# A change to a kernel

A Trainium2 kernel in raw Bass. Each change is traced through the code before it is run; then its result is given, and at the end why.

## The kernel

This version passes the check below.

~~~python
from contextlib import ExitStack
import numpy as np
import concourse.bass as bass
from concourse import mybir
ACT = mybir.ActivationFunctionType
ALU = mybir.AluOpType
F32 = mybir.dt.float32
F32R = mybir.dt.float32r
I32 = mybir.dt.int32
P = 128
NUM_TABLES = 26
F = NUM_TABLES + 1
LOOKED_UP = (8, 12, 17, 19, 20, 22, 24, 26)
GATHERED = [f for f in range(1, F) if f not in LOOKED_UP]
GROUP = 4
PARTS = 2
def evenly_spaced(features, most):
    runs = []
    for f in features:
        run = runs[-1] if runs else []
        if run and len(run) < most and (len(run) == 1 or f - run[-1] == run[-1] - run[-2]):
            run.append(f)
        else:
            runs.append([f])
    return runs
GROUPS = evenly_spaced(GATHERED, GROUP)
NG = len(GROUPS)
NL = len(LOOKED_UP)
SET = NL // 2
assert NL % 4 == 0
PLACES = []
for k in range(2):
    n, copies = SET * k, []
    for run in evenly_spaced(LOOKED_UP[SET * k:SET * (k + 1)], SET):
        copies.append((n, run))
        n += len(run)
    PLACES.append(copies)
NPLACES = sum(len(copies) for copies in PLACES)
QUAD = 32
NQUAD = P // QUAD
HALVES = 2
PER_QUAD = P // HALVES // NQUAD
PAIR = 2 * P
WIDE = 2 * PAIR
SLOTS = 4
RUNS = 3
RUN = -(-WIDE // RUNS)
assert RUNS * RUN == WIDE + 1
CHUNKS = 3
TRIPLES = []
ZROWS = 0
for t in range(0, F - 1, CHUNKS):
    TRIPLES.append((t, t + 1, ZROWS, F - 1 - t))
    ZROWS += F - 1 - t
assert ZROWS <= P
LAST_PACKS = {"sp": [x for n, x in enumerate(TRIPLES) if n % 3 < 2],
              "pool": [x for n, x in enumerate(TRIPLES) if n % 3 == 2]}
def tower(nc, bottomT, ids, ids_looked, tables, W1, b1, W2, b2, W3, out):
    B = bottomT.shape[1]
    TILES = B // P
    NPAIR_TILES = B // PAIR
    NWIDE = B // WIDE
    assert B % WIDE == 0
    H1, H2 = W1.shape[1], W2.shape[1]
    M1, M2 = H1 // P, H2 // P
    chunk_rows = [ZROWS] * CHUNKS + [P]
    NPAIRS = F * (F - 1) // 2
    V = tables[LOOKED_UP[0] - 1].shape[0]
    VCHUNKS = -(-V // P)
    VROWS = V // VCHUNKS
    assert VROWS * VCHUNKS == V and all(tables[f - 1].shape[0] == V for f in LOOKED_UP)
    HALF_CHUNKS = VCHUNKS // 2
    SMALL_SLOTS = F * PAIR // (VCHUNKS * P)
    STAGED_ROWS = VCHUNKS * P // WIDE
    assert VCHUNKS % 2 == 0 and STAGED_ROWS * WIDE == VCHUNKS * P
    assert NL - STAGED_ROWS * (NL - SMALL_SLOTS) > 1
    PACKED = 16 * len(TRIPLES)
    with ExitStack() as ctx:
        def sb(name, shape, dt=F32):
            return ctx.enter_context(nc.sbuf_tensor(name, shape, dt))
        def sem(name):
            return ctx.enter_context(nc.semaphore(name))
        identity = sb("identity", [P, P])
        ids_all = sb("ids_all", [P, TILES, NUM_TABLES], I32)
        ids_now = sb("ids_now", [P, SLOTS, NUM_TABLES], I32)
        rows = [sb(f"rows{p}", [P, len(GATHERED), P]) for p in range(2)]
        embT = sb("embT", [P, PAIR, F])
        row_number_i = sb("row_number_i", [P, VCHUNKS], I32)
        row_number = sb("row_number", [P, VCHUNKS])
        ids_wide = sb("ids_wide", [P, SET, RUNS, RUN + 1], I32)
        onehot = [sb(f"onehot{b}", [P, HALF_CHUNKS, WIDE + 1], F32R) for b in range(2)]
        parts = sb("parts", [P, NL, PARTS, VCHUNKS, P], F32R)
        staged = sb("staged", [P, NL, WIDE])
        bottom = [sb(f"bottom{b}", [P, PAIR]) for b in range(2)]
        gram = sb("gram", [P, F, PAIR])
        in_gram = gram[0:VROWS].rearrange("p f s -> p (f s)")[:, 0:SMALL_SLOTS * VCHUNKS * P].rearrange(
            "p (n c d) -> p n c d", n=SMALL_SLOTS, c=VCHUNKS)
        def small(n):
            if n < SMALL_SLOTS:
                return in_gram[:, n]
            a = NL - STAGED_ROWS * (NL - n)
            return staged[0:VROWS, a:a + STAGED_ROWS, :].rearrange("p n (c d) -> p (n c) d", d=P)
        z = sb("z", [P, CHUNKS, PAIR])
        w1 = sb("w1", [P, CHUNKS + 1, H1])
        w2 = sb("w2", [P, M1, H2])
        w3 = sb("w3", [P, M2])
        bias1 = sb("bias1", [P, M1])
        bias2 = sb("bias2", [P, M2])
        h1 = sb("h1", [P, M1, PAIR])
        h2 = sb("h2", [P, M2, PAIR])
        y = sb("y", [1, PAIR])
        turned = [ctx.enter_context(nc.psum_tensor(f"turned{b}", [P, GROUP, P], F32)) for b in range(2)]
        gram_ps = [ctx.enter_context(nc.psum_tensor(f"gram_ps{h}", [P, PER_QUAD, F], F32)) for h in range(HALVES)]
        looked_ps = [ctx.enter_context(nc.psum_tensor(f"looked_ps{b}", [P, WIDE], F32)) for b in range(2)]
        mlp_ps = [ctx.enter_context(nc.psum_tensor(f"mlp_ps{b}", [P, 512], F32)) for b in range(2)]
        y_ps = mlp_ps[0][0:1, 0:PAIR]
        ids_loaded = sem("ids_loaded")
        bottom_loaded = sem("bottom_loaded")
        weights_loaded = sem("weights_loaded")
        identity_zero = sem("identity_zero")
        identity_ready = sem("identity_ready")
        first_ids_loaded = sem("first_ids_loaded")
        ids_staged = sem("ids_staged")
        tile_begun = sem("tile_begun")
        gathered = [[sem(f"gathered{p}_{g}") for g in range(NG)] for p in range(2)]
        group_turned = sem("group_turned")
        group_placed = sem("group_placed")
        bottom_placed = sem("bottom_placed")
        wide_loaded = [sem(f"wide_loaded{k}") for k in range(SET)]
        numbers_made = sem("numbers_made")
        numbers_ready = sem("numbers_ready")
        small_loaded = [sem(f"small_loaded{n}") for n in range(NL)]
        high_cast = sem("high_cast")
        low_cast = sem("low_cast")
        onehot_built = sem("onehot_built")
        looked_up = sem("looked_up")
        looked_staged = sem("looked_staged")
        lookup_placed = sem("lookup_placed")
        w1_zero = sem("w1_zero")
        gram_done = sem("gram_done")
        gram_moved = sem("gram_moved")
        last_moved = sem("last_moved")
        last_packed = {q: sem(f"last_packed_{q}") for q in LAST_PACKS}
        z_packed = sem("z_packed")
        h1_done = sem("h1_done")
        h1_ready = sem("h1_ready")
        h2_done = sem("h2_done")
        h2_ready = sem("h2_ready")
        y_done = sem("y_done")
        y_ready = sem("y_ready")
        y_stored = sem("y_stored")
        WEIGHT_LOADS = F - 1 + 1 + 4
        LAST = NPAIR_TILES - 1
        FIRST_BY_ACT = range(2)
        LATER_BY_ACT = range(2 + SET, NL)
        AHEAD = 2
        def halves_of(k):
            return [(n, half) for n in range(SET * k, SET * (k + 1)) for half in range(2)]
        def first_turns(n):
            p, slot = n // SET, n % SET
            return [(p, g) for g in range(NG) if 1 + g * (SET - 1) // NG == slot]
        block = ctx.enter_context(nc.Block())
        def move_gram_half(engine, copy, moved, i, p, h, quads):
            engine.wait_ge(gram_done, HALVES * (2 * i + p) + h + 1)
            for c in quads:
                s = P * p + (h * NQUAD + c) * PER_QUAD
                ins = copy(gram[0:F, :, s:s + PER_QUAD],
                           gram_ps[h][QUAD * c:QUAD * c + F, :, :].rearrange("f s g -> f g s"))
            ins.then_inc(moved, 1)
        def place_group(engine, copy, i, p, g):
            features = GROUPS[g]
            n = len(features)
            step = features[1] - features[0] if n > 1 else 1
            engine.wait_ge(group_turned, NG * (2 * i + p) + g + 1)
            copy(embT[:, P * p:P * p + P, features[0]:features[-1] + 1:step],
                 turned[(NG * p + g) % 2][:, 0:n, :].rearrange("p f s -> p s f")).then_inc(group_placed, 1)
        def pack_last(engine, queue):
            engine.wait_ge(h1_done, M1 * LAST)
            engine.wait_ge(last_moved, 2 * HALVES)
            for f, g, row, n in LAST_PACKS[queue]:
                engine.dma_start(z[row:row + n, :, P:PAIR], gram[g:g + n, f:f + CHUNKS, P:PAIR]
                                 ).then_inc(last_packed[queue], 16)
        def load_small(engine, n):
            engine.dma_start(small(n), tables[LOOKED_UP[n] - 1].rearrange("(p c) d -> p c d", p=VROWS)).then_inc(small_loaded[n], 16)
        @block.sync
        def _(sp):
            def load_wide(q, n, first=False):
                if not (first and n < SET):
                    sp.wait_ge(onehot_built, 2 * (NL * q + n - SET + 1))
                sp.dma_start(ids_wide[:, n % SET, :, 0:RUN],
                             ids_looked[0:1, bass.ds(RUNS * RUN * (NL * q + n), RUNS * RUN)]
                             .to_broadcast([P, RUNS * RUN]).rearrange("p (r c) -> p r c", r=RUNS)
                             ).then_inc(wide_loaded[n % SET], 16)
            def load_bottom(i, b):
                sp.dma_start(bottom[b][:], bottomT[:, bass.ds(PAIR * i, PAIR)]).then_inc(bottom_loaded, 16)
            sp.dma_start(ids_now[:], ids[0:SLOTS * P, :].rearrange("(t p) f -> p t f", p=P)
                         ).then_inc(first_ids_loaded, 16)
            for n in range(SET):
                load_wide(0, n, True)
                load_small(sp, len(FIRST_BY_ACT) + n)
            sp.dma_start(ids_all[:], ids.rearrange("(t p) f -> p t f", p=P)).then_inc(ids_loaded, 16)
            for b in range(2):
                load_bottom(b, b)
            for n in range(SET, NL):
                load_wide(0, n, True)
            sp.wait_ge(w1_zero, 1)
            w1_row = 0
            for f in range(F - 1):
                first_f, first_g, row, n = TRIPLES[f // CHUNKS]
                row += f + 1 - first_g
                n = F - 1 - f
                sp.dma_start(w1[row:row + n, f - first_f, :], W1[w1_row:w1_row + n, :]).then_inc(weights_loaded, 16)
                w1_row += n
            sp.dma_start(w1[:, CHUNKS, :], W1[NPAIRS:NPAIRS + P, :]).then_inc(weights_loaded, 16)
            for n in range(SET):
                load_wide(1, n)
            def pack(j, moved, at=0, width=PAIR, b=None, first=False):
                if not first:
                    sp.wait_ge(h1_done, M1 * j)
                    if b is not None:
                        load_bottom(j + 1, b)
                sp.wait_ge(gram_moved, HALVES * moved)
                for f, g, row, n in TRIPLES:
                    sp.dma_start(z[row:row + n, :, at:at + width],
                                 gram[g:g + n, f:f + CHUNKS, at:at + width]).then_inc(z_packed, 16)
            pack(0, 2, first=True)
            for n in range(SET, NL):
                load_wide(1, n)
            with sp.Fori(2, NWIDE) as q:
                for k in range(2):
                    j = 2 * q - 3 + k
                    pack(j, 2 * j + 2, b=k)
                    for n in range(SET * k, SET * (k + 1)):
                        load_wide(q, n)
            for j in range(LAST - 2, LAST):
                pack(j, 2 * j + 2, b=(j + 1) % 2)
            pack(LAST, TILES - 1, 0, P)
            pack_last(sp, "sp")
        @block.gpsimd
        def _(pool):
            pool.memset(identity[:], 0.0).then_inc(identity_zero, 1)
            pool.wait_ge(identity_zero, 1)
            pool.affine_select(out=identity[:], in_=identity[:], compare_op=ALU.not_equal, fill=1.0, base=0,
                               pattern=[[-1, P]], channel_multiplier=1).then_inc(identity_ready, 1)
            pool.iota(row_number_i[:], pattern=[[1, VCHUNKS]], base=0, channel_multiplier=VCHUNKS).then_inc(numbers_made, 1)
            pool.memset(w1[:, 0:CHUNKS, :], 0.0).then_inc(w1_zero, 1)
            def gather(i, p, slot, first=False):
                if first:
                    pool.wait_ge(first_ids_loaded, 16)
                else:
                    pool.wait_ge(group_turned, NG * (2 * i + p - 1))
                pool.sem_inc(tile_begun, 1)
                for g, features in enumerate(GROUPS):
                    for f in features:
                        pool.indirect_dma_start(
                            rows[p][:, GATHERED.index(f), :], None, tables[f - 1],
                            bass.IndirectOffsetOnAxis(ap=ids_now[:, slot, f - 1:f], axis=0),
                        ).then_inc(gathered[p][g], 16)
            for p in range(2):
                gather(0, p, p, True)
            for p in range(2):
                gather(1, p, 2 + p)
            with pool.Fori(1, NPAIR_TILES // 2) as d:
                for e in range(2):
                    for p in range(2):
                        i = 2 * d + e
                        pool.wait_ge(ids_staged, 2 * i + p - SLOTS + 1)
                        gather(i, p, 2 * e + p)
            pack_last(pool, "pool")
        @block.tensor
        def _(pe):
            def look_up(q, n, half, first=False):
                if first and half == 0:
                    pe.wait_ge(low_cast, n + 1)
                pe.wait_ge(onehot_built, 2 * (NL * q + n) + half + 1)
                if half == 0 and not (first and n < 2):
                    pe.wait_ge(looked_staged, NL * q + n - 1)
                for c in range(HALF_CHUNKS):
                    for part in range(PARTS):
                        mm = pe.matmul(looked_ps[n % 2][:], parts[0:VROWS, n, part, HALF_CHUNKS * half + c, :],
                                       onehot[half][0:VROWS, c, 0:WIDE], start=(half == 0 and c == 0 and part == 0),
                                       stop=(half == 1 and c == HALF_CHUNKS - 1 and part == PARTS - 1))
                mm.then_inc(looked_up, 1)
            def turn(i, p, g, first=False):
                b = (NG * p + g) % 2
                pe.wait_ge(gathered[p][g], 16 * len(GROUPS[g]) * (i + 1))
                if not (first and NG * p + g < 2):
                    pe.wait_ge(group_placed, NG * (2 * i + p) + g - 1)
                for k, f in enumerate(GROUPS[g]):
                    mm = pe.transpose(turned[b][:, k, :], rows[p][:, GATHERED.index(f), :], identity[:])
                mm.then_inc(group_turned, 1)
            def grams(i, p, h, first=False):
                pe.wait_ge(group_placed, NG * (2 * i + p + 1))
                pe.wait_ge(bottom_placed, i + 1)
                pe.wait_ge(lookup_placed, NPLACES * (i + 1))
                if not first:
                    pe.wait_ge(gram_moved, HALVES * (2 * i + p - 1) + h + 1)
                for q in range(PER_QUAD):
                    for c in range(NQUAD):
                        e = embT[:, P * p + (h * NQUAD + c) * PER_QUAD + q, :]
                        mm = pe.matmul(gram_ps[h][QUAD * c:QUAD * c + F, q, :], e, e, start=True, stop=True)
                mm.then_inc(gram_done, 1)
            def look_up_phase(i, q=None, k=None):
                halves = halves_of(k) if q is not None else []
                for m in range(max(len(halves), NG)):
                    if k == 0 and m < HALVES:
                        grams(i - 1, 1, m)
                    if m < len(halves):
                        look_up(q, *halves[m])
                    if k != 0 and m < HALVES:
                        grams(i - 1, 1, m)
                    if m < NG:
                        turn(i, 0, m)
            def mlp(j, b, width=PAIR, at=0, grams_of=None, turn_of=None, first=False, last=False):
                if last:
                    for q in LAST_PACKS:
                        pe.wait_ge(last_packed[q], 16 * len(LAST_PACKS[q]))
                else:
                    pe.wait_ge(z_packed, PACKED * (j + 1))
                for m in range(M1):
                    if m == 0 and not first:
                        pe.wait_ge(y_ready, j)
                    if m >= 2:
                        pe.wait_ge(h1_ready, M1 * j + m - 1)
                    for k, n in enumerate(chunk_rows):
                        x = z[0:n, k, at:at + width] if k < CHUNKS else bottom[b][:, at:at + width]
                        mm = pe.matmul(mlp_ps[m % 2][:, 0:width], w1[0:n, k, P * m:P * m + P], x,
                                       start=(k == 0), stop=(k == CHUNKS))
                    mm.then_inc(h1_done, 1)
                    if grams_of is not None and m < HALVES:
                        grams(grams_of, 0, m)
                    if turn_of is not None:
                        turn(turn_of, 1, m)
                for m in range(M2):
                    for k in range(M1):
                        if m == 0:
                            pe.wait_ge(h1_ready, M1 * j + max(k + 1, M1 - 1))
                        mm = pe.matmul(mlp_ps[m % 2][:, 0:width], w2[:, k, P * m:P * m + P], h1[:, k, 0:width],
                                       start=(k == 0), stop=(k == M1 - 1))
                    mm.then_inc(h2_done, 1)
                    if turn_of is not None:
                        for g in range(M1 + m, NG, M2):
                            turn(turn_of, 1, g)
                for k in range(M2):
                    pe.wait_ge(h2_ready, M2 * j + k + 1)
                    mm = pe.matmul(y_ps[:, 0:width], w3[:, k:k + 1], h2[:, k, 0:width], start=(k == 0), stop=(k == M2 - 1))
                mm.then_inc(y_done, 1)
            pe.wait_ge(identity_ready, 1)
            for n in range(NL):
                for half in range(2):
                    look_up(0, n, half, True)
                for p, g in first_turns(n):
                    turn(0, p, g, True)
            for h in range(HALVES):
                grams(0, 0, h, True)
            look_up_phase(1, 1, 0)
            pe.wait_ge(weights_loaded, 16 * WEIGHT_LOADS)
            mlp(0, 0, grams_of=1, turn_of=1, first=True)
            look_up_phase(2, 1, 1)
            mlp(1, 1, grams_of=2, turn_of=2)
            with pe.Fori(2, NWIDE) as q:
                for k in range(2):
                    i = 2 * q - 1 + k
                    look_up_phase(i, q, k)
                    mlp(i - 1, k, grams_of=i, turn_of=i)
            look_up_phase(LAST)
            for h in range(HALVES):
                grams(LAST, 0, h)
            mlp(LAST - 1, 0, turn_of=LAST)
            for h in range(HALVES):
                grams(LAST, 1, h)
            mlp(LAST, 1, P, 0)
            mlp(LAST + 1, 1, P, P, last=True)
        @block.vector
        def _(dve):
            def stage_ids(t, slot):
                dve.tensor_copy(ids_now[:, slot, :], ids_all[:, bass.ds(t, 1), :].rearrange("p a f -> p (a f)")).then_inc(ids_staged, 1)
            def build_onehot(q, n, half, first=False):
                dve.wait_ge(wide_loaded[n % SET], 16 * (2 * q + n // SET + 1))
                if not (first and n == 0):
                    dve.wait_ge(looked_up, 2 * (NL * q + n) + half - 1)
                for c in range(HALF_CHUNKS):
                    k = HALF_CHUNKS * half + c
                    ins = dve.tensor_scalar(onehot[half][:, c, :], ids_wide[:, n % SET, :, 0:RUN],
                                            row_number[:, k:k + 1], None, ALU.is_equal)
                ins.then_inc(onehot_built, 1)
            def place_bottom(i, b, first=False):
                dve.wait_ge(bottom_loaded, 16 * (i + 1))
                if not first:
                    dve.wait_ge(gram_done, 2 * HALVES * i)
                dve.tensor_copy(embT[:, :, 0], bottom[b][:]).then_inc(bottom_placed, 1)
            def place(i, p, g):
                if g == 0:
                    dve.wait_ge(gram_done, HALVES * (2 * i + p - 1))
                place_group(dve, dve.tensor_copy, i, p, g)
            def cast_low(n):
                dve.wait_ge(high_cast, n + 1)
                dve.tensor_tensor(parts[0:VROWS, n, 1], small(n), parts[0:VROWS, n, 0].bitcast(F32),
                                  ALU.subtract).then_inc(low_cast, 1)
            dve.wait_ge(numbers_made, 1)
            dve.tensor_copy(row_number[:], row_number_i[:]).then_inc(numbers_ready, 1)
            dve.wait_ge(numbers_ready, 1)
            for n in range(NL):
                build_onehot(0, n, 0, True)
                cast_low(n)
                build_onehot(0, n, 1, True)
                if n == SET:
                    place_bottom(0, 0, True)
            dve.wait_ge(ids_loaded, 16)
            dve.wait_ge(group_turned, 2 * NG)
            def turn_of_pair(i, b, q=None, k=None, stage=True):
                if stage:
                    for p in range(2):
                        stage_ids(2 * i + 2 + p, 2 * (1 - b) + p)
                halves = halves_of(k) if q is not None else []
                if k == 0:
                    for half in halves[0:AHEAD]:
                        build_onehot(q, *half)
                for m in range(max(len(halves), NG)):
                    if m + AHEAD < len(halves):
                        build_onehot(q, *halves[m + AHEAD])
                    if m < NG:
                        place(i, 0, m)
                place_bottom(i, b)
                for g in range(NG):
                    place(i, 1, g)
                    if k == 0 and 2 <= g < 2 + AHEAD:
                        build_onehot(q, *halves_of(1)[g - 2])
            turn_of_pair(1, 1, 1, 0)
            turn_of_pair(2, 0, 1, 1)
            with dve.Fori(2, NWIDE) as q:
                for k in range(2):
                    turn_of_pair(2 * q - 1 + k, 1 - k, q, k)
            turn_of_pair(LAST, 1, stage=False)
            for h in range(HALVES):
                move_gram_half(dve, dve.tensor_copy, last_moved, LAST, 1, h, range(NQUAD // 2, NQUAD))
        @block.scalar
        def _(act):
            def stage_lookup(q, n, first=False):
                if not first:
                    act.wait_ge(lookup_placed, 2 * NPLACES * q)
                elif n >= NL - STAGED_ROWS * (NL - SMALL_SLOTS):
                    act.wait_ge(low_cast, NL - (NL - 1 - n) // STAGED_ROWS)
                act.wait_ge(looked_up, 2 * (NL * q + n + 1))
                act.copy(staged[:, n, :], looked_ps[n % 2][:]).then_inc(looked_staged, 1)
            def place_lookups(q, b, k):
                act.wait_ge(looked_staged, NL * q + SET * (k + 1))
                for n, features in PLACES[k]:
                    step = features[1] - features[0] if len(features) > 1 else 1
                    act.copy(embT[:, :, features[0]:features[-1] + 1:step],
                             staged[:, n:n + len(features), PAIR * b:PAIR * (b + 1)].rearrange("p n s -> p s n")
                             ).then_inc(lookup_placed, 1)
            def cast_high(n):
                act.wait_ge(small_loaded[n], 16)
                act.copy(parts[0:VROWS, n, 0], small(n)).then_inc(high_cast, 1)
            for n in (*FIRST_BY_ACT, *LATER_BY_ACT):
                load_small(act, n)
            for n in range(2):
                cast_high(n)
            for n in range(NL):
                if n + 2 < NL:
                    cast_high(n + 2)
                stage_lookup(0, n, True)
                for p, g in first_turns(n):
                    place_group(act, act.copy, 0, p, g)
                if n % SET == SET - 1:
                    place_lookups(0, 0, n // SET)
            act.dma_start(w2[:], W2.rearrange("(k p) n -> p k n", p=P)).then_inc(weights_loaded, 16)
            for tile, dram in ((w3, W3), (bias1, b1), (bias2, b2)):
                act.dma_start(tile[:], dram).then_inc(weights_loaded, 16)
            def move_gram(i, p, h, first=False):
                if p == 0 and h == 0 and not first:
                    act.wait_ge(z_packed, PACKED * i)
                move_gram_half(act, act.copy, gram_moved, i, p, h, range(NQUAD))
            def mlp(j, column, width=PAIR, grams_of=None, first=False):
                for m in range(M1):
                    act.wait_ge(h1_done, M1 * j + m + 1)
                    if m == 0 and not first:
                        act.wait_ge(h2_done, M2 * j)
                    act.activation(h1[:, m, 0:width], mlp_ps[m % 2][:, 0:width], ACT.Relu,
                                   bias=bias1[:, m:m + 1]).then_inc(h1_ready, 1)
                    if grams_of is not None and m < HALVES:
                        move_gram(grams_of, 0, m)
                for m in range(M2):
                    act.wait_ge(h2_done, M2 * j + m + 1)
                    if m == 0 and not first:
                        act.wait_ge(y_done, j)
                    act.activation(h2[:, m, 0:width], mlp_ps[m % 2][:, 0:width], ACT.Relu,
                                   bias=bias2[:, m:m + 1]).then_inc(h2_ready, 1)
                act.wait_ge(y_done, j + 1)
                if not first:
                    act.wait_ge(y_stored, 16 * j)
                act.copy(y[:, 0:width], y_ps[:, 0:width]).then_inc(y_ready, 1)
                act.wait_ge(y_ready, j + 1)
                act.dma_start(out[:, bass.ds(column, width)], y[:, 0:width]).then_inc(y_stored, 16)
            def look_up_phase(i, q=None, k=None):
                for h in range(HALVES):
                    move_gram(i - 1, 1, h)
                if k == 1:
                    place_lookups(q, 0, 0)
                    for n in range(SET, NL):
                        stage_lookup(q, n)
                    place_lookups(q, 0, 1)
                else:
                    for m in range(2):
                        place_lookups(q - 1 if q is not None else NWIDE - 1, 1, m)
                    if q is not None:
                        for n in range(SET):
                            stage_lookup(q, n)
            for h in range(HALVES):
                move_gram(0, 0, h, True)
            look_up_phase(1, 1, 0)
            act.wait_ge(weights_loaded, 16 * WEIGHT_LOADS)
            mlp(0, 0, grams_of=1, first=True)
            look_up_phase(2, 1, 1)
            mlp(1, PAIR, grams_of=2)
            with act.Fori(2, NWIDE) as q:
                for k in range(2):
                    i = 2 * q - 1 + k
                    look_up_phase(i, q, k)
                    mlp(i - 1, PAIR * (i - 1), grams_of=i)
            look_up_phase(LAST)
            mlp(LAST - 1, PAIR * (LAST - 1), grams_of=LAST)
            for h in range(HALVES):
                move_gram_half(act, act.copy, last_moved, LAST, 1, h, range(0, NQUAD // 2))
            mlp(LAST, B - PAIR, P)
            mlp(LAST + 1, B - P, P)
            act.wait_ge(y_stored, 16 * (LAST + 2))
def kernel(**inputs):
    import concourse.bacc as bacc
    from concourse.bass_utils import run_bass_kernel_spmd
    nc = bacc.Bacc("TRN2", target_bir_lowering=False, num_devices=1)
    arrays = {}
    def dram(name, a):
        arrays[name] = np.ascontiguousarray(a)
        return nc.dram_tensor(name, arrays[name].shape, mybir.dt.from_np(arrays[name].dtype), kind="ExternalInput").ap()
    bottomT = dram("bottomT", np.asarray(inputs["r_bottom_output"]).T)
    ids = dram("ids", inputs["ids"])
    ids_looked = dram("ids_looked", np.pad(np.asarray(inputs["ids"])[:, [f - 1 for f in LOOKED_UP]].reshape(
        -1, WIDE, NL).transpose(0, 2, 1), ((0, 0), (0, 0), (0, 1))).reshape(1, -1))
    tables = [dram(f"tbl_{n}", inputs[f"tbl_{n}"]) for n in range(NUM_TABLES)]
    W1 = dram("W1", inputs["W_top1"])
    b1 = dram("b1", np.asarray(inputs["b_top1"]).reshape(-1, P).T)
    W2 = dram("W2", inputs["W_top2"])
    b2 = dram("b2", np.asarray(inputs["b_top2"]).reshape(-1, P).T)
    W3 = dram("W3", np.asarray(inputs["W_top3"]).reshape(-1, P).T)
    B = arrays["ids"].shape[0]
    out = nc.dram_tensor("out", (1, B), F32, kind="ExternalOutput").ap()
    tower(nc, bottomT, ids, ids_looked, tables, W1, b1, W2, b2, W3, out)
    r = run_bass_kernel_spmd(nc, [arrays], core_ids=[0])
    return np.asarray(r.results[0]["out"]).reshape(B, 1)
~~~

## The check

Each version is built for the chip and then run in the instruction-level simulator with its race detector on. The run must end, and the outputs must be finite and agree with the reference within bounds. A version can fail by a data race, a semaphore race, a deadlock, NaN or inf, wrong values, a read of memory that it has not written, or a refusal by the build. The simulator fills memory that was never written with NaN and refuses most reads of bytes that still belong to an earlier tile.

## Change 1, to the kernel above

~~~diff
--- before.py
+++ after.py
@@ -10,7 +10,8 @@
 P = 128
 NUM_TABLES = 26
 F = NUM_TABLES + 1
-LOOKED_UP = (8, 12, 17, 19, 20, 22, 24, 26)
+SETS = ((2, 12, 22, 19, 20), (8, 17, 26, 24))
+LOOKED_UP = SETS[0] + SETS[1]
 GATHERED = [f for f in range(1, F) if f not in LOOKED_UP]
 GROUP = 4
 PARTS = 2
@@ -26,16 +27,16 @@
 GROUPS = evenly_spaced(GATHERED, GROUP)
 NG = len(GROUPS)
 NL = len(LOOKED_UP)
-SET = NL // 2
-assert NL % 4 == 0
+FIRST = [0, len(SETS[0]), NL]
+SET_OF = [0] * len(SETS[0]) + [1] * len(SETS[1])
 PLACES = []
 for k in range(2):
-    n, copies = SET * k, []
-    for run in evenly_spaced(LOOKED_UP[SET * k:SET * (k + 1)], SET):
+    n, copies = 0, []
+    for run in evenly_spaced(SETS[k], NL):
         copies.append((n, run))
         n += len(run)
     PLACES.append(copies)
-NPLACES = sum(len(copies) for copies in PLACES)
+NPLACES = 2
 QUAD = 32
 NQUAD = P // QUAD
 HALVES = 2
@@ -43,6 +44,8 @@
 PAIR = 2 * P
 WIDE = 2 * PAIR
 SLOTS = 4
+WIDE_SLOTS = 3
+assert NL % WIDE_SLOTS == 0
 RUNS = 3
 RUN = -(-WIDE // RUNS)
 assert RUNS * RUN == WIDE + 1
@@ -71,9 +74,7 @@
     assert VROWS * VCHUNKS == V and all(tables[f - 1].shape[0] == V for f in LOOKED_UP)
     HALF_CHUNKS = VCHUNKS // 2
     SMALL_SLOTS = F * PAIR // (VCHUNKS * P)
-    STAGED_ROWS = VCHUNKS * P // WIDE
-    assert VCHUNKS % 2 == 0 and STAGED_ROWS * WIDE == VCHUNKS * P
-    assert NL - STAGED_ROWS * (NL - SMALL_SLOTS) > 1
+    assert VCHUNKS % 2 == 0
     PACKED = 16 * len(TRIPLES)
     with ExitStack() as ctx:
         def sb(name, shape, dt=F32):
@@ -87,19 +88,16 @@
         embT = sb("embT", [P, PAIR, F])
         row_number_i = sb("row_number_i", [P, VCHUNKS], I32)
         row_number = sb("row_number", [P, VCHUNKS])
-        ids_wide = sb("ids_wide", [P, SET, RUNS, RUN + 1], I32)
+        ids_wide = sb("ids_wide", [P, WIDE_SLOTS, RUNS, RUN + 1], I32)
         onehot = [sb(f"onehot{b}", [P, HALF_CHUNKS, WIDE + 1], F32R) for b in range(2)]
         parts = sb("parts", [P, NL, PARTS, VCHUNKS, P], F32R)
-        staged = sb("staged", [P, NL, WIDE])
+        staged = [sb("staged0", [P, len(SETS[0]), WIDE]), sb("staged1", [P, len(SETS[1]), PAIR])]
         bottom = [sb(f"bottom{b}", [P, PAIR]) for b in range(2)]
         gram = sb("gram", [P, F, PAIR])
         in_gram = gram[0:VROWS].rearrange("p f s -> p (f s)")[:, 0:SMALL_SLOTS * VCHUNKS * P].rearrange(
             "p (n c d) -> p n c d", n=SMALL_SLOTS, c=VCHUNKS)
         def small(n):
-            if n < SMALL_SLOTS:
-                return in_gram[:, n]
-            a = NL - STAGED_ROWS * (NL - n)
-            return staged[0:VROWS, a:a + STAGED_ROWS, :].rearrange("p n (c d) -> p (n c) d", d=P)
+            return in_gram[:, n % SMALL_SLOTS]
         z = sb("z", [P, CHUNKS, PAIR])
         w1 = sb("w1", [P, CHUNKS + 1, H1])
         w2 = sb("w2", [P, M1, H2])
@@ -126,7 +124,7 @@
         group_turned = sem("group_turned")
         group_placed = sem("group_placed")
         bottom_placed = sem("bottom_placed")
-        wide_loaded = [sem(f"wide_loaded{k}") for k in range(SET)]
+        wide_loaded = [sem(f"wide_loaded{k}") for k in range(WIDE_SLOTS)]
         numbers_made = sem("numbers_made")
         numbers_ready = sem("numbers_ready")
         small_loaded = [sem(f"small_loaded{n}") for n in range(NL)]
@@ -151,14 +149,12 @@
         y_stored = sem("y_stored")
         WEIGHT_LOADS = F - 1 + 1 + 4
         LAST = NPAIR_TILES - 1
-        FIRST_BY_ACT = range(2)
-        LATER_BY_ACT = range(2 + SET, NL)
+        SMALL_BY_ACT = 2
         AHEAD = 2
         def halves_of(k):
-            return [(n, half) for n in range(SET * k, SET * (k + 1)) for half in range(2)]
+            return [(n, half) for n in range(FIRST[k], FIRST[k + 1]) for half in range(2)]
         def first_turns(n):
-            p, slot = n // SET, n % SET
-            return [(p, g) for g in range(NG) if 1 + g * (SET - 1) // NG == slot]
+            return [(p, g) for p in range(2) for g in range(NG) if (1, NL - 4)[p] + g // 2 == n]
         block = ctx.enter_context(nc.Block())
         def move_gram_half(engine, copy, moved, i, p, h, quads):
             engine.wait_ge(gram_done, HALVES * (2 * i + p) + h + 1)
@@ -180,29 +176,30 @@
             for f, g, row, n in LAST_PACKS[queue]:
                 engine.dma_start(z[row:row + n, :, P:PAIR], gram[g:g + n, f:f + CHUNKS, P:PAIR]
                                  ).then_inc(last_packed[queue], 16)
+        def load_wide(engine, q, n):
+            engine.dma_start(ids_wide[:, n % WIDE_SLOTS, :, 0:RUN],
+                             ids_looked[0:1, bass.ds(RUNS * RUN * (NL * q + n), RUNS * RUN)]
+                             .to_broadcast([P, RUNS * RUN]).rearrange("p (r c) -> p r c", r=RUNS)
+                             ).then_inc(wide_loaded[n % WIDE_SLOTS], 16)
         def load_small(engine, n):
             engine.dma_start(small(n), tables[LOOKED_UP[n] - 1].rearrange("(p c) d -> p c d", p=VROWS)).then_inc(small_loaded[n], 16)
         @block.sync
         def _(sp):
-            def load_wide(q, n, first=False):
-                if not (first and n < SET):
-                    sp.wait_ge(onehot_built, 2 * (NL * q + n - SET + 1))
-                sp.dma_start(ids_wide[:, n % SET, :, 0:RUN],
-                             ids_looked[0:1, bass.ds(RUNS * RUN * (NL * q + n), RUNS * RUN)]
-                             .to_broadcast([P, RUNS * RUN]).rearrange("p (r c) -> p r c", r=RUNS)
-                             ).then_inc(wide_loaded[n % SET], 16)
             def load_bottom(i, b):
                 sp.dma_start(bottom[b][:], bottomT[:, bass.ds(PAIR * i, PAIR)]).then_inc(bottom_loaded, 16)
             sp.dma_start(ids_now[:], ids[0:SLOTS * P, :].rearrange("(t p) f -> p t f", p=P)
                          ).then_inc(first_ids_loaded, 16)
-            for n in range(SET):
-                load_wide(0, n, True)
-                load_small(sp, len(FIRST_BY_ACT) + n)
+            for n in range(WIDE_SLOTS):
+                load_wide(sp, 0, n)
+                load_small(sp, SMALL_BY_ACT + n)
+            for n in range(SMALL_BY_ACT + WIDE_SLOTS, SMALL_SLOTS):
+                load_small(sp, n)
             sp.dma_start(ids_all[:], ids.rearrange("(t p) f -> p t f", p=P)).then_inc(ids_loaded, 16)
             for b in range(2):
                 load_bottom(b, b)
-            for n in range(SET, NL):
-                load_wide(0, n, True)
+            for n in range(SMALL_SLOTS, NL):
+                sp.wait_ge(low_cast, n - SMALL_SLOTS + 1)
+                load_small(sp, n)
             sp.wait_ge(w1_zero, 1)
             w1_row = 0
             for f in range(F - 1):
@@ -212,8 +209,6 @@
                 sp.dma_start(w1[row:row + n, f - first_f, :], W1[w1_row:w1_row + n, :]).then_inc(weights_loaded, 16)
                 w1_row += n
             sp.dma_start(w1[:, CHUNKS, :], W1[NPAIRS:NPAIRS + P, :]).then_inc(weights_loaded, 16)
-            for n in range(SET):
-                load_wide(1, n)
             def pack(j, moved, at=0, width=PAIR, b=None, first=False):
                 if not first:
                     sp.wait_ge(h1_done, M1 * j)
@@ -224,14 +219,10 @@
                     sp.dma_start(z[row:row + n, :, at:at + width],
                                  gram[g:g + n, f:f + CHUNKS, at:at + width]).then_inc(z_packed, 16)
             pack(0, 2, first=True)
-            for n in range(SET, NL):
-                load_wide(1, n)
             with sp.Fori(2, NWIDE) as q:
                 for k in range(2):
                     j = 2 * q - 3 + k
                     pack(j, 2 * j + 2, b=k)
-                    for n in range(SET * k, SET * (k + 1)):
-                        load_wide(q, n)
             for j in range(LAST - 2, LAST):
                 pack(j, 2 * j + 2, b=(j + 1) % 2)
             pack(LAST, TILES - 1, 0, P)
@@ -274,7 +265,7 @@
                     pe.wait_ge(low_cast, n + 1)
                 pe.wait_ge(onehot_built, 2 * (NL * q + n) + half + 1)
                 if half == 0 and not (first and n < 2):
-                    pe.wait_ge(looked_staged, NL * q + n - 1)
+                    pe.wait_ge(looked_staged, NL * q + n - (1 if n > 0 else 0))
                 for c in range(HALF_CHUNKS):
                     for part in range(PARTS):
                         mm = pe.matmul(looked_ps[n % 2][:], parts[0:VROWS, n, part, HALF_CHUNKS * half + c, :],
@@ -376,12 +367,12 @@
             def stage_ids(t, slot):
                 dve.tensor_copy(ids_now[:, slot, :], ids_all[:, bass.ds(t, 1), :].rearrange("p a f -> p (a f)")).then_inc(ids_staged, 1)
             def build_onehot(q, n, half, first=False):
-                dve.wait_ge(wide_loaded[n % SET], 16 * (2 * q + n // SET + 1))
+                dve.wait_ge(wide_loaded[n % WIDE_SLOTS], 16 * (NL // WIDE_SLOTS * q + n // WIDE_SLOTS + 1))
                 if not (first and n == 0):
                     dve.wait_ge(looked_up, 2 * (NL * q + n) + half - 1)
                 for c in range(HALF_CHUNKS):
                     k = HALF_CHUNKS * half + c
-                    ins = dve.tensor_scalar(onehot[half][:, c, :], ids_wide[:, n % SET, :, 0:RUN],
+                    ins = dve.tensor_scalar(onehot[half][:, c, :], ids_wide[:, n % WIDE_SLOTS, :, 0:RUN],
                                             row_number[:, k:k + 1], None, ALU.is_equal)
                 ins.then_inc(onehot_built, 1)
             def place_bottom(i, b, first=False):
@@ -404,7 +395,7 @@
                 build_onehot(0, n, 0, True)
                 cast_low(n)
                 build_onehot(0, n, 1, True)
-                if n == SET:
+                if n == NL // 2:
                     place_bottom(0, 0, True)
             dve.wait_ge(ids_loaded, 16)
             dve.wait_ge(group_turned, 2 * NG)
@@ -436,35 +427,43 @@
                 move_gram_half(dve, dve.tensor_copy, last_moved, LAST, 1, h, range(NQUAD // 2, NQUAD))
         @block.scalar
         def _(act):
-            def stage_lookup(q, n, first=False):
+            def stage_lookup(q, n, first=False, load=None):
+                k = SET_OF[n]
                 if not first:
                     act.wait_ge(lookup_placed, 2 * NPLACES * q)
-                elif n >= NL - STAGED_ROWS * (NL - SMALL_SLOTS):
-                    act.wait_ge(low_cast, NL - (NL - 1 - n) // STAGED_ROWS)
                 act.wait_ge(looked_up, 2 * (NL * q + n + 1))
-                act.copy(staged[:, n, :], looked_ps[n % 2][:]).then_inc(looked_staged, 1)
+                if k == 0:
+                    act.copy(staged[0][:, n, :], looked_ps[n % 2][:]).then_inc(looked_staged, 1)
+                else:
+                    place = act.copy(embT[:, :, LOOKED_UP[n]], looked_ps[n % 2][:, 0:PAIR])
+                    if n == NL - 1:
+                        place.then_inc(lookup_placed, 1)
+                    act.copy(staged[1][:, n - FIRST[1], :], looked_ps[n % 2][:, PAIR:WIDE]).then_inc(looked_staged, 1)
+                if load is not None:
+                    load_wide(act, load, (n + WIDE_SLOTS) % NL)
             def place_lookups(q, b, k):
-                act.wait_ge(looked_staged, NL * q + SET * (k + 1))
+                act.wait_ge(looked_staged, NL * q + FIRST[k + 1])
                 for n, features in PLACES[k]:
                     step = features[1] - features[0] if len(features) > 1 else 1
-                    act.copy(embT[:, :, features[0]:features[-1] + 1:step],
-                             staged[:, n:n + len(features), PAIR * b:PAIR * (b + 1)].rearrange("p n s -> p s n")
-                             ).then_inc(lookup_placed, 1)
+                    at = PAIR * b if k == 0 else 0
+                    place = act.copy(embT[:, :, features[0]:features[-1] + 1:step],
+                                     staged[k][:, n:n + len(features), at:at + PAIR].rearrange("p n s -> p s n"))
+                place.then_inc(lookup_placed, 1)
             def cast_high(n):
                 act.wait_ge(small_loaded[n], 16)
                 act.copy(parts[0:VROWS, n, 0], small(n)).then_inc(high_cast, 1)
-            for n in (*FIRST_BY_ACT, *LATER_BY_ACT):
+            for n in range(SMALL_BY_ACT):
                 load_small(act, n)
             for n in range(2):
                 cast_high(n)
             for n in range(NL):
                 if n + 2 < NL:
                     cast_high(n + 2)
-                stage_lookup(0, n, True)
+                stage_lookup(0, n, True, int(n + WIDE_SLOTS >= NL))
                 for p, g in first_turns(n):
                     place_group(act, act.copy, 0, p, g)
-                if n % SET == SET - 1:
-                    place_lookups(0, 0, n // SET)
+                if n == FIRST[1] - 1:
+                    place_lookups(0, 0, 0)
             act.dma_start(w2[:], W2.rearrange("(k p) n -> p k n", p=P)).then_inc(weights_loaded, 16)
             for tile, dram in ((w3, W3), (bias1, b1), (bias2, b2)):
                 act.dma_start(tile[:], dram).then_inc(weights_loaded, 16)
@@ -498,15 +497,17 @@
                     move_gram(i - 1, 1, h)
                 if k == 1:
                     place_lookups(q, 0, 0)
-                    for n in range(SET, NL):
-                        stage_lookup(q, n)
-                    place_lookups(q, 0, 1)
+                    for n in range(FIRST[1], NL):
+                        if n + WIDE_SLOTS < NL:
+                            stage_lookup(q, n, load=q)
+                        else:
+                            stage_lookup(q, n, load=q + 1)
                 else:
                     for m in range(2):
                         place_lookups(q - 1 if q is not None else NWIDE - 1, 1, m)
                     if q is not None:
-                        for n in range(SET):
-                            stage_lookup(q, n)
+                        for n in range(FIRST[1]):
+                            stage_lookup(q, n, load=q)
             for h in range(HALVES):
                 move_gram(0, 0, h, True)
             look_up_phase(1, 1, 0)
@@ -537,7 +538,7 @@
     bottomT = dram("bottomT", np.asarray(inputs["r_bottom_output"]).T)
     ids = dram("ids", inputs["ids"])
     ids_looked = dram("ids_looked", np.pad(np.asarray(inputs["ids"])[:, [f - 1 for f in LOOKED_UP]].reshape(
-        -1, WIDE, NL).transpose(0, 2, 1), ((0, 0), (0, 0), (0, 1))).reshape(1, -1))
+        -1, WIDE, NL).transpose(0, 2, 1), ((0, 1), (0, 0), (0, 1))).reshape(1, -1))
     tables = [dram(f"tbl_{n}", inputs[f"tbl_{n}"]) for n in range(NUM_TABLES)]
     W1 = dram("W1", inputs["W_top1"])
     b1 = dram("b1", np.asarray(inputs["b_top1"]).reshape(-1, P).T)
~~~

### Trace

1. The diff, hunk by hunk.
 - Constants: `LOOKED_UP` grows from 8 to 9 features (2 is new) in two sets of 5 and 4. `SET` gives way to `FIRST = [0, 5, 9]` and `SET_OF`. `PLACES` is indexed inside a set, and `NPLACES = 2`.
 - `WIDE_SLOTS = 3` for `ids_wide`.
 - `staged` becomes two tensors, [P,5,512] and [P,4,256]. `small(n)` uses only `gram`, modulo `SMALL_SLOTS`.
 - `halves_of` and `first_turns` are reindexed.
 - `load_wide` loses its wait and moves mostly to the scalar queue. SP loads the late small tables behind `low_cast`.
 - PE: the `looked_staged` threshold for n = 0. DVE: wide slot index, count, and the trip of `place_bottom`.
 - ACT: set 1 writes `embT` straight from PSUM. `place_lookups` increments once per call.
 - Host: one extra row of `ids_looked`.

2. Names and groups. Is any old name left? `SET`, `FIRST_BY_ACT`, `LATER_BY_ACT` and `STAGED_ROWS` have every use replaced. `GATHERED` has 17 features, grouped [1,3], [4..7], [9,10,11], [13..16], [18,21], [23,25]; NG = 6, still even, so `(NG * p + g) % 2` alternates. `PLACES[0]` = (0,[2,12,22]), (3,[19,20]); `PLACES[1]` = (0,[8,17,26]), (3,[24]). The slices 2:23:10 and 8:27:9 name exactly those columns.

3. Small tables. The old asserts allow VCHUNKS of 4 or 8 (12 gives 8 − 3·4, below 2). At 8, `SMALL_SLOTS` = 54 // 8 = 6. At 4 it would be 13, and `load_small(sp, 9)` would index past nine entries. V is not printed; 8 fits a design that recycles slots. The assert that the other looked-up tables' row counts equal V, which is now table 2's, also rests on unseen inputs.
 With 6 slots, ACT loads 0 and 1, SP loads 2, 3, 4, then 5, then 6, 7, 8 after `low_cast` reaches 1, 2, 3. Slot 0 is overwritten by n = 6. Its readers are `cast_high(0)` and `cast_low(0)`; `cast_low` waits `high_cast`, so `low_cast >= 1` covers both. `gram` is first overwritten by `move_gram(0, 0, h, True)`, after `gram_done`; PE reached those grams only after `low_cast` 9. All slots are free by then.

4. Does the first loop stall? ACT at n = 4 needs `small_loaded[6]`, hence `low_cast` 1, reached by DVE at n = 0. At n = 6 it needs `small_loaded[8]`, hence `low_cast` 3. `cast_low(2)` follows `build_onehot(0,2,0)`, which needs `looked_up` 3; PE gives that after `look_up(0,1,0)`, with no staging wait for n < 2. SP has no earlier wait. No cycle here.
 DVE's `build_onehot(0,3,0)` needs the load issued after `stage_lookup(0,0)`, which needs `looked_up` 2 only. In general build n needs stage n − 3, behind work already issued.
 `first_turns` puts p = 0 at n = 1, 2, 3 and p = 1 at n = 5, 6, 7, two groups each. For g = 2 and 3 at n = 2, PE needs `group_placed` 1 and 2, supplied by ACT at n = 1. For p = 1, g = 0 it needs 5, supplied at n = 3.

5. `load_wide` without a wait: can it overwrite a slot being read? `stage_lookup(q,n)` first waits `looked_up >= 2 * (NL * q + n + 1)`. PE reached that count only after `onehot_built` covered both halves of n, so DVE has finished reading slot n % 3. The load is for (n + 3) % 9, the same slot because 9 is divisible by 3. The chain DVE, PE, ACT orders it.

6. Is the right batch loaded and counted? First loop: n = 0..5 load q = 0, indices 3..8; n = 6, 7, 8 load q = 1, indices 0..2, because `int(n + WIDE_SLOTS >= NL)` is 1. Later, phase k = 0 has n = 0..4 with `load=q`, indices 3..7. Phase k = 1 has n = 5 loading 8 at q, and 6..8 loading 0..2 at q + 1. Each slot gets three loads per q, and DVE waits 16·(3q + n // 3 + 1). At q = 1, n = 4 that is 16·5, the fifth load of slot 1. Each load is issued after DVE consumed the previous one, so two are never in flight on one semaphore; the Trainium skill's DMA page warns of that sharing, and it does not arise. At the last q the loads index q = NWIDE, and the padding `((0, 1), (0, 0), (0, 1))` provides that row.

7. PSUM parity with odd NL. n = 8 uses bank 0, and so does n = 0 of the next q. PE waits 9q + 0 for n = 0, covering n = 8. For n = 1 it waits 9q, covering n = 7 in bank 1. For n = 2 it waits 9q + 1. ACT's set 1 reads the bank twice, and only the second copy increments `looked_staged`. ACT is strict FIFO in the Trainium skill's PSUM page, so the first read precedes it. The two `onehot` buffers need the previous n at the same half; `2 * (NL * q + n) + half - 1` is that count.

8. Direct `embT` writes: can they land before old grams finish? In phase i = 2q, `move_gram(i - 1, 1, h)` waits for `gram_done` up to 4i before `place_lookups` and the stages. All grams of pair i − 1 are done. In the first loop no gram has read `embT`.
 Counts: pair 2q gets one increment from `place_lookups(q,0,0)` and one from n = 8. Pair 2q + 1 gets two from the b = 1 calls. PE waits 2(i + 1). Unmarked copies precede a marked copy on the same in-order engine.
 `staged[1]` holds columns 256..511, read with `at = 0` only at b = 1, since the set-1 call at b = 0 is gone. Restaging waits 4q, after those reads.

9. Steady-state deadlock, q = 2. In k = 0, DVE builds two halves ahead. At m = 4 it needs load (2,3), issued after `stage_lookup(2,0)`, which needs `looked_up` 38, PE's m = 1. PE's m = 0 and 1 need the two prebuilt halves and older placements. PE at m = 4 needs `looked_staged` 19, from that same stage. `build_onehot(2,5,0)`, after `place(i,1,2)`, needs load (2,5) after stage 2, which ACT performs before its mlp. In k = 1, build of n = 8 at m = 4 needs stage 5, that is `looked_up` 48 from PE's m = 1, plus gram moves from PE's m = 0 and 1. No cycle appears. In the last phase, `q` is None and only b = 1 placements run.

10. Space. Growth is `parts` +8192, `staged` −2048, `ids_wide` −2064, `rows` −1024: net +3056 bytes. With assumed widths 512 and 256 and VCHUNKS 8, the total without `ids_all` is 208976. `ids_all` adds 104 bytes per tile against about 208 KiB (224 KiB less 16). B = 4096 gives 212304, which fits by about 500 before padding of small tensors. B = 8192 would give 215632 and not fit. B is not printed, so this stays the real doubt.

11. Legality. The new copies are ScalarE fp32 PSUM reads into strided SBUF, allowed. The scalar queue may issue these plain DMAs. No fault was found in ordering, counts or values. The riskiest access is the unguarded reload of `ids_wide`, closed by `act.wait_ge(looked_up, 2 * (NL * q + n + 1))`. The forecast is a pass, with a build refusal for space, or an unequal table 2, as the remaining risk.

Verdict before the run: it passes the check (chance of passing: 83 in 100).

### Result

The version failed with a semaphore race.

~~~text
SemaphoreRace: DVE (I-3737) waits for semaphore $101 bottom_loaded >= 16, which can be met by SP (I-61) (incremented it to 16) and also by SP (I-62) (incremented it to 32): on hardware the wait may pass after either.
~~~

## Trying a fix

The message says that DVE's `bottom_loaded >= 16`, the wait of `place_bottom(0, 0, True)`, can be met by SP's I-61 or by SP's I-62. These are likely `load_bottom(0, 0)` and `load_bottom(1, 1)`, issued back to back on one semaphore. Sixteen increments mixed from two DMAs in flight do not prove that `bottom[0]` has landed. Before change 1, DVE reached this wait after `build_onehot(0, 4, 0)`, which needed a wide load that SP issued after both bottom loads on its own queue; that likely closed the case. Moving `load_wide` to ACT, index 4 included, removed it. A repair can order the second increment after the first load's completion. Holding back load 1 on SP does this for any DVE order. Later bottom loads already follow `h1_done`, hence `bottom_placed`.

~~~diff
--- before.py
+++ after.py
@@ -196,9 +196,10 @@
                 load_small(sp, n)
             sp.dma_start(ids_all[:], ids.rearrange("(t p) f -> p t f", p=P)).then_inc(ids_loaded, 16)
-            for b in range(2):
-                load_bottom(b, b)
+            load_bottom(0, 0)
             for n in range(SMALL_SLOTS, NL):
                 sp.wait_ge(low_cast, n - SMALL_SLOTS + 1)
                 load_small(sp, n)
+            sp.wait_ge(bottom_loaded, 16)
+            load_bottom(1, 1)
             sp.wait_ge(w1_zero, 1)
             w1_row = 0
~~~

Only load 0 can raise `bottom_loaded` to 16, and load 1 is issued after that count, so its increments follow the ones that DVE counts. SP's new wait depends on its own earlier DMA alone, and `bottom[1]` is first needed in `turn_of_pair(1, 1, 1, 0)`, so no cycle arises. Counts and space stay as they were. The remaining risk is a fault hidden so far, such as the final `ids_wide` loads, which nothing waits for. Chance of passing: 82 in 100.

The patched version failed with a semaphore race.

~~~text
SemaphoreRace: The program ends on core 0 but no engine of the core is ordered after these semaphore increments. Wait for each on core 0 before the program ends (a plain Pool drain also waits for Pool's own DMAs):
  semaphore $123 wide_loaded0: Activation (I-4809) (incremented it to 208)
  semaphore $124 wide_loaded1: Activation (I-4822) (incremented it to 208)
  semaphore $125 wide_loaded2: Activation (I-4837) (incremented it to 208)
~~~

### A second try, on top of the first

The run shows the `bottom_loaded` race gone; another fault that it hid now shows. The message says that the program ends with no engine ordered after the increments to 208 of `wide_loaded0`, `wide_loaded1` and `wide_loaded2`, from ACT's I-4809, I-4822 and I-4837. In the last loop trip, n = 6, 7, 8 call `stage_lookup(q, n, load=q + 1)`, which loads indices 0, 1, 2 of batch NWIDE. DVE's largest wait per slot is 16·3·NWIDE; these loads bring 16·(3·NWIDE + 1), which is 208 for NWIDE = 4. No build uses that batch. Change 1 set this off by loading one batch ahead inside the loop. A repair can wait for each slot's final count. The end of ACT's program, beside the `y_stored` wait, does so without peeling the loop.

~~~diff
--- before.py
+++ after.py
@@ -528,4 +528,6 @@
             mlp(LAST, B - PAIR, P)
             mlp(LAST + 1, B - P, P)
+            for k in range(WIDE_SLOTS):
+                act.wait_ge(wide_loaded[k], 16 * (NL // WIDE_SLOTS * NWIDE + 1))
             act.wait_ge(y_stored, 16 * (LAST + 2))
 def kernel(**inputs):
~~~

Each slot receives 3·NWIDE loads that DVE consumes and one surplus load, so the new waits ask for exactly 208, the value in the message. No increment is left out, so they cannot race with a later one, and the DMAs are already issued, so they cannot deadlock. The message lists no other semaphore. Wrong values, checked only once the run completes, remain the main risk; the recount of batches and slots found none. Chance of passing: 90 in 100.

The patched version passed the check.

The pass confirms both patches together; the second message had shown the `bottom_loaded` race gone. It does not prove the patched version on a chip, where it was not run. The patch cures both faults. It gives up the overlap of `load_bottom(1, 1)` with load 0 and puts it behind the late small tables, more order than needed. The three surplus loads stay; peeling the last loop trip would drop them. A semaphore per `bottom` buffer would also mend the first fault.

## Why change 1 failed

The deciding rule is on the Trainium skill's DMA page: a semaphore counts the SDMA engines that have finished, so with two DMAs in flight on it, 16 does not mean that the first has landed. What protected the wait was the SDMA engines' strongly ordered semaphore write behind the bottom loads, in a DMA that DVE had already waited for.

The second rule is the check's: some engine must be ordered after every DMA's increment before the program ends.

A chip would be exposed to the first fault too: early engines of the second load can fill the count, so `bottom[0]` could be read partly stale (not run).

The trace in hindsight. Step 1 listed "the trip of `place_bottom`", but no later step visited `if n == NL // 2` or the wait inside. The trip is still 4, so the hunk looks inert. What went unchecked was which wait stood before it on DVE and which queue fed that wait.

Step 4 traced the first loop only for stalls. Step 6 cited the warning about two DMAs sharing a semaphore and rightly cleared `wide_loaded`, but did not apply it to `bottom_loaded`. Listing what the removed SP loop `for n in range(SET, NL): load_wide(0, n, True)` had ordered would have led there.

Step 6 also noted the loads at q = NWIDE without asking who waits for their end; the patched version adds that wait. Step 11's "No fault was found in ordering" overlooks both, and step 10's space doubt did not materialise.

To carry over. When DMA loads move from one queue to another, list the other DMAs issued before them on the old queue, and recheck each wait that relied on their having landed, above all a wait for 16 on a semaphore with two loads in flight. Where a loop now loads one batch ahead, ask also who waits for the last loads.
